# A change to a kernel

A Trainium2 kernel in Tile for eight cores. Each change is traced through the code before it is run; then its result is given, and at the end why.

## The inputs

From the reference program:

~~~python
kernel_name = 'mk_xattn_ffn_d1_seqx_r2_e02f20'
~~~

The reference program's inputs, by name, type and shape, before any split over the cores:

~~~text
x: bfloat16 [4, 1024, 1024]
ctx_512: bfloat16 [4, 1024, 256]
L0_xattn_W0: bfloat16 [8, 256, 128]
L0_xattn_a_self0: bfloat16 [8, 128]
L0_xattn_a_neigh0: bfloat16 [8, 128]
L0_xattn_b0: bfloat16 [8, 128]
L0_xattn_W1: bfloat16 [8, 1024, 128]
L0_xattn_a_self1: bfloat16 [8, 128]
L0_xattn_a_neigh1: bfloat16 [8, 128]
L0_xattn_b1: bfloat16 [8, 128]
L0_ffn_Wr: bfloat16 [1024, 1]
L0_ffn_br: bfloat16 [1]
L0_ffn_W1: bfloat16 [1024, 4096]
L0_ffn_b1: bfloat16 [4096]
L0_ffn_W2: bfloat16 [4096, 1024]
L0_ffn_b2: bfloat16 [1024]
~~~

## The kernel

This version passes the check below. Lines that stand in the diff are not repeated here, as marked.

~~~python
from contextlib import ExitStack
import numpy as np
from concourse import bass, mybir
from concourse.libnrt import PhysicalAddress, logical_to_physical_core_id, get_dma_mask_from_physical
from concourse.masks import make_identity
BF16 = mybir.dt.bfloat16
F32 = mybir.dt.float32
I32 = mybir.dt.int32
ALU = mybir.AluOpType
AF = mybir.ActivationFunctionType
AX = mybir.AxisListType
ET = mybir.EngineType
NARMS = 256
P = 128
D = 1024
EPS = 1e-5
MASK = 1e10
def input_shard_spec():
    return {}
def route(arm, rank):
    lg = arm.logical - arm.logical % 8 + rank
# ... lines 22 to 29 stand in the diff
    tab = np.zeros((8, P, 12), np.float32)
    for c in range(8):
        for t in range(4):
            n = c * 512 + t * 128 + np.arange(P)
            tab[c, :, t] = n // 64
            tab[c, :, 4 + t] = n % 64
        tab[c, :, 8:10] = (0.6 * 2.0 ** -23, 1e-30) if c % 2 else 0.0
    tab_d = nc.inline_tensor(tab, name="core_table")
    with tc.sbuf_pool(name="shared", bufs=1) as sh, tc.sbuf_pool(name="wts", bufs=1) as wp, \
            tc.sbuf_pool(name="work", bufs=1) as sb, tc.psum_pool(name="ps", bufs=1) as pp:
        f_rem = sh.tile([P, 4, D], BF16, name="f_rem")
        l_rem = sh.tile([P, 4], F32, name="l_rem")
        fx_rem = sh.tile([P, D + 10], BF16, name="fx_rem")
        r_rem = sh.tile([P, D], BF16, name="r_rem")
        rbox = sh.tile([P, 3, D + 2], BF16, name="rbox")
        inbox = [nc.dram_tensor(f"inbox{t}", [7, P, D], BF16) for t in range(4)]
        def psum(shape, dtype=F32):
            return pp.tile(shape, dtype, name="acc", tag="acc", bufs=4)
        pid = nc.sync.partition_id()
        half = pid % 2
        opid = nc.s_assert_within(pid + 1 - half * 2, 0, 7)
        stack = ExitStack()
        ep = stack.enter_context(tc.sbuf_pool(name="early", bufs=1))
        x_sb = sb.tile([P, 4, D], BF16, name="x_sb")
        def load_x(a, b):
            for k in range(2):
                nc.sync.dma_start(
                    out=x_sb[:, a:b, k * 512:(k + 1) * 512],
                    in_=x8[bass.ds(pid, 1), a * P:b * P, bass.ds((half if k == 0 else 1 - half) * 512, 512)].rearrange("c (t p) d -> p (c t) d", p=P))
        ctx_sb = ep.tile([P, 8, 256], BF16, name="ctx_sb")
        w0_sb = ep.tile([P, 2, D], BF16, name="w0_sb")
        b0_sb = ep.tile([P, 8], BF16, name="b0_sb")
        b1_sb = ep.tile([P, D], BF16, name="b1_sb")
        w1_sb = wp.tile([P, 8, 8, 128], BF16, name="w1_sb")
        w1_in = ins["L0_xattn_W1"][:, :, :].rearrange("h (p k) o -> p h (k o)", k=8)
        load_x(0, 1)
        load_x(1, 2)
        for k, i in ((0, pid), (1, opid)):
            nc.sync.dma_start(out=ctx_sb[:, 4 * k:4 * k + 4, :], in_=ctx8[bass.ds(i, 1), :, :].rearrange("c (t p) f -> p (c t) f", p=P))
        load_x(2, 4)
        for j in range(2):
            nc.sync.dma_start(out=w0_sb[:, j].rearrange("p (h o) -> p h o", h=8),
                              in_=ins["L0_xattn_W0"][:, :, :].rearrange("h (p j) o -> j p h o", j=2)[j])
        nc.sync.dma_start(out=b0_sb[:], in_=ins["L0_xattn_b0"][:, :].rearrange("h o -> (h o)").rearrange("(p k) -> p k", k=8))
        for h in range(0, 8, 4):
            nc.sync.dma_start(out=w1_sb[:, h:h + 4].rearrange("p h k o -> p h (k o)"), in_=w1_in[:, h:h + 4])
        nc.sync.dma_start(out=b1_sb[:], in_=ins["L0_xattn_b1"][:, :].rearrange("h o -> (h o)").partition_broadcast(P))
        tab_sb = wp.tile([P, 12], F32, name="tab_sb")
        nc.sync.dma_start(out=tab_sb[:], in_=tab_d[bass.ds(pid, 1), :, :].rearrange("c p f -> p (c f)"))
        wr_sb = wp.tile([P, D], BF16, name="wr_sb")
        nc.sync.dma_start(out=wr_sb[:], in_=ins["L0_ffn_Wr"][:, :].rearrange("d o -> (d o)").partition_broadcast(P))
        br_sb = wp.tile([P, 1], BF16, name="br_sb")
        nc.sync.dma_start(out=br_sb[:], in_=ins["L0_ffn_br"][:].partition_broadcast(P))
        b2_sb = wp.tile([1, D], BF16, name="b2_sb")
        nc.sync.dma_start(out=b2_sb[:], in_=ins["L0_ffn_b2"][:].unsqueeze(0))
        fb1_sb = wp.tile([16, P], BF16, name="fb1_sb")
        nc.sync.dma_start(out=fb1_sb[:], in_=ins["L0_ffn_b1"][bass.ds(half * 2048, 2048)].rearrange("(i p) -> i p", p=P))
        wf1 = wp.tile([P, 8, 2048], BF16, name="wf1")
        wf1_in = ins["L0_ffn_W1"][:, bass.ds(half * 2048, 2048)].rearrange("(k p) f -> p k f", p=P)
        wf2 = wp.tile([P, 16, D], BF16, name="wf2")
        wf2_in = ins["L0_ffn_W2"][bass.ds(half * 2048, 2048), :].rearrange("(k p) f -> p k f", p=P)
        def load_ffn(i, after):
            for dst, src, n in ((wf1, wf1_in, 2), (wf2, wf2_in, 4)):
                sl = slice(i * n, (i + 1) * n)
                nc.vector.tensor_copy(out=dst[0:1, sl, 0:1], in_=after[0:1, 0:1].unsqueeze(1).broadcast_to([1, n, 1]))
                nc.sync.dma_start(out=dst[:, sl, :], in_=src[:, sl, :])
        ident = wp.tile([P, P], BF16, name="ident")
        make_identity(nc, ident[:])
        ones_row = wp.tile([1, P], BF16, name="ones_row")
        nc.gpsimd.memset(ones_row[:], 1.0)
        mhalf = wp.tile([P, 1], F32, name="mhalf")
        nc.gpsimd.memset(mhalf[:], -0.5)
        diag8 = ep.tile([8, 8, P], BF16, name="diag8")
        nc.gpsimd.memset(diag8[:], 1.0)
        nc.gpsimd.affine_select(out=diag8[:], in_=diag8[:], pattern=[[1, 8], [0, P]], compare_op=ALU.is_equal,
                                fill=0.0, base=0, channel_multiplier=-1)
        warm = wp.tile([P, 512], BF16, name="warm")
        nc.vector.memset(warm[:], 0.0)
        tiny = wp.tile([P, 1], F32, name="tiny")
        nc.scalar.activation(out=tiny[:], in_=warm[:, 0:1], func=AF.Exp)
        def keep_warm(n, src=None):
            w_ps = psum([P, 512])
# ... lines 112 to 122 stand in the diff
                cc.wait_inc(sem, 16, acquire=[dst])
            at = sb.tile([P, 8, 512], BF16, name="at")
            f_own = sb.tile([P, 4, D], BF16, name="f_own")
            mv = wp.tile([P, 4, 2], F32, name="mv")
            mx = wp.tile([P, 4], F32, name="mx")
            sc = wp.tile([P, 4], F32, name="sc")
            ex, den, ca, hT = ([None] * 4 for _ in range(4))
            def mask(t):
                xt = x_sb[:, t, :]
# ... lines 132 to 217 stand in the diff
            ident32 = wp.tile([P, P], F32, name="ident32")
            make_identity(nc, ident32[:])
            ones32 = wp.tile([P, P], F32, name="ones32")
            nc.gpsimd.memset(ones32[:], 1.0)
            iota_s = wp.tile([P, P], F32, name="iota_s")
            nc.gpsimd.iota(iota_s[:], pattern=[[1, P]], base=0, channel_multiplier=0, allow_small_or_imprecise_dtypes=True)
            tie = wp.tile([P, 4, 512], BF16, name="tie")
            nc.gpsimd.memset(tie[:], -0.5)
            nc.gpsimd.affine_select(out=tie[:], in_=tie[:], pattern=[[-128, 4], [1, 512]], compare_op=ALU.is_ge,
                                    fill=0.5, base=0, channel_multiplier=-1)
            stack.close()
            lp = stack.enter_context(tc.sbuf_pool(name="late", bufs=1, reuse_waits="tile"))
            y_sb = lp.tile([P, 4, D], BF16, name="y_sb")
            base = lp.tile([P, 4, D], BF16, name="base")
            lg = lp.tile([P, 4], F32, name="lg")
# ... lines 233 to 239 stand in the diff
            bsc = lp.tile([P, 4], F32, name="bsc")
            bbi = lp.tile([P, 4], F32, name="bbi")
            z1 = [None] * 4
            def z1_part(t, src, j0, halves):
# ... lines 244 to 278 stand in the diff
                    r = arm.logical % 8
                    if r == 0:
                        cc.wait_inc(s_in[t], 3 * 16 + 4 * 8, acquire=[inbox[t][:, :, :]])
                    else:
                        cc.remote_dma(inbox[t][r - 1], base[:, t, :], remote_sem=s_in[t], **route(arm, 0))
                for arm in tc.SwitchCoreId([ET.SP], n=NARMS):
                    if arm.logical % 8 == 0:
                        nc.sync.dma_start(out=rows[t, 0], in_=base[:, t, :])
                        nc.sync.dma_start(out=rows[t, 1:8], in_=inbox[t][:, :, :])
            for t in range(2):
                z1[t] = psum([P, D])
                z1_part(t, f_own, 0, (0, 1))
# ... lines 291 to 364 stand in the diff
            b_ps = psum([P, D])
# ... lines 366 to 420 stand in the diff
                    done = []
                    def scatter(rows):
                        one = nc.gpsimd.indirect_dma_start(
                            out=out_rows, out_offset=bass.IndirectOffsetOnAxis(ap=rows[:, D:D + 2].bitcast(I32), axis=0),
                            in_=rows[:, 0:D], in_offset=None, bounds_check=4095, oob_is_err=False)
                        for d in done:
                            tc.declare_no_dep(one.ins, d, reason="disjoint rows")
                        done.append(one.ins)
                    scatter(r_sum[:])
                    cc.wait_inc(s_rb, 16 + 2 * 8, acquire=[rbox[:]])
                    for b in range(3):
                        scatter(rbox[:, b, :])
                elif r % 2 == 0:
                    cc.remote_dma(rbox[:, r // 2 - 1, :], r_sum[:], remote_sem=s_rb, **route(arm, 0))
            stack.close()
~~~

## The check

Each version is built for the chip and then run in the instruction-level simulator with its race detector on. The run must end, and the outputs must be finite and agree with the reference within bounds. A version can fail by a data race, a semaphore race, a deadlock, NaN or inf, wrong values, a read of memory that it has not written, or a refusal by the build. The simulator fills memory that was never written with NaN and refuses most reads of bytes that still belong to an earlier tile. Tile gives a tile its slot at its first write; tiles of one tag take their slots in the order in which the code first writes them, while other ready work may be reordered; a deadlock over slots is found when the kernel is built.

## Change 1, to the kernel above

~~~diff
--- before.py
+++ after.py
@@ -22,8 +22,14 @@
     ph = logical_to_physical_core_id(lg, arm.node_id_4 & 1, trn_type="TRN2")
     pa = PhysicalAddress.from_phys(ph)
     return dict(pid=pa.pnc, routing_id=pa.rid, dma_engine_mask=get_dma_mask_from_physical(arm.pa.phys, ph))
+class InOrder:
+    def __init__(self, tc, engine):
+        self.tc, self.engine = tc, engine
+    def __getattr__(self, name):
+        return lambda *args, **kw: self.tc.keep_in_program_order(getattr(self.engine, name)(*args, **kw))
 def kernel(tc, ins, outs):
     nc = tc.nc
+    ve, ac, pe = InOrder(tc, nc.vector), InOrder(tc, nc.scalar), InOrder(tc, nc.tensor)
     out_rows = outs[0][:, :, :].flatten_outer_dims()
     x8 = ins["x"][:, :, :].rearrange("b (h n) d -> (b h) n d", h=2)
     ctx8 = ins["ctx_512"][:, :, :].rearrange("b (h n) d -> (b h) n d", h=2)
@@ -112,11 +118,12 @@
             for _ in range(n):
                 nc.tensor.matmul(w_ps[:], lhsT=warm[:, 0:P], rhs=warm[:] if src is None else src, start=True, stop=True)
         keep_warm(20)
+        nc.vector.memset(r_rem[:], 0.0)
         dpid = nc.vector.partition_id()
         dhalf = dpid % 2
-        with tc.collective(replica_groups=[list(range(8))], sems=12,
+        with tc.collective(replica_groups=[list(range(8))], sems=13,
                            shared_outs=[f_rem[:], l_rem[:], fx_rem[:], r_rem[:], rbox[:]] + [i[:, :, :] for i in inbox]) as cc:
-            s_f, s_in, (s_l, s_fx, s_r, s_rb) = cc.sems[0:4], cc.sems[4:8], cc.sems[8:12]
+            s_f, s_in, s_r, (s_l, s_fx, s_rb) = cc.sems[0:4], cc.sems[4:8], cc.sems[8:10], cc.sems[10:13]
             def swap(dst, src, sem):
                 for arm in tc.SwitchCoreId([ET.Pool], n=NARMS):
                     cc.remote_dma(dst, src, remote_sem=sem, **route(arm, (arm.logical % 8) ^ 1))
@@ -132,86 +139,86 @@
                 tt = slice(t, t + 1)
                 st = sb.tile([P, 2, 6], F32, name="st", bufs=2)
                 for c in range(2):
-                    tc.keep_in_program_order(nc.vector.bn_stats(out=st[:, c, :], in_=xt[:, c * 512:(c + 1) * 512]))
-                nc.vector.bn_aggr(out=mv[:, t, :], in_=st[:].rearrange("p a b -> p (a b)"))
-                nc.vector.tensor_scalar(out=sc[:, tt], in0=mv[:, t, 1:2], scalar1=EPS, scalar2=None, op0=ALU.add)
+                    ve.bn_stats(out=st[:, c, :], in_=xt[:, c * 512:(c + 1) * 512])
+                ve.bn_aggr(out=mv[:, t, :], in_=st[:].rearrange("p a b -> p (a b)"))
+                ve.tensor_scalar(out=sc[:, tt], in0=mv[:, t, 1:2], scalar1=EPS, scalar2=None, op0=ALU.add)
                 nc.gpsimd.tensor_tensor(out=sc[:, tt], in0=sc[:, tt], in1=mhalf[:], op=ALU.pow)
                 m1 = ep.tile([P, 512], BF16, name="m1", bufs=2)
-                tc.keep_in_program_order(nc.vector.tensor_tensor(out=m1[:], in0=xt[:, 0:512], in1=xt[:, 512:1024], op=ALU.max))
-                nc.vector.tensor_tensor(out=m1[:, 0:256], in0=m1[:, 0:256], in1=m1[:, 256:512], op=ALU.max)
-                nc.vector.tensor_reduce(out=mx[:, tt], in_=m1[:, 0:256], axis=AX.X, op=ALU.max)
+                ve.tensor_tensor(out=m1[:], in0=xt[:, 0:512], in1=xt[:, 512:1024], op=ALU.max)
+                ve.tensor_tensor(out=m1[:, 0:256], in0=m1[:, 0:256], in1=m1[:, 256:512], op=ALU.max)
+                ve.tensor_reduce(out=mx[:, tt], in_=m1[:, 0:256], axis=AX.X, op=ALU.max)
                 dd = ep.tile([P, D], BF16, name="dd", bufs=2)
-                nc.vector.tensor_scalar(out=dd[:], in0=xt, scalar1=mx[:, tt], scalar2=MASK, op0=ALU.subtract, op1=ALU.mult)
-                ex[t] = ep.tile([P, D], BF16, name="ex", bufs=2)
-                den[t] = sb.tile([P, 1], F32, name="den", bufs=2)
-                nc.scalar.activation(out=ex[t][:], in_=dd[:], func=AF.Exp, scale=sc[:, tt], accum_out=den[t][:])
+                ve.tensor_scalar(out=dd[:], in0=xt, scalar1=mx[:, tt], scalar2=MASK, op0=ALU.subtract, op1=ALU.mult)
+                ex[t] = ep.tile([P, D], BF16, name="ex", bufs=4)
+                den[t] = sb.tile([P, 1], F32, name="den", bufs=4)
+                ac.activation(out=ex[t][:], in_=dd[:], func=AF.Exp, scale=sc[:, tt], accum_out=den[t][:])
             def spread(t):
-                nc.vector.reciprocal(out=den[t][:], in_=den[t][:])
+                ve.reciprocal(out=den[t][:], in_=den[t][:])
                 dgn = sb.tile([P, P], BF16, name="dgn", bufs=2)
-                nc.vector.tensor_scalar(out=dgn[:], in0=ident[:], scalar1=den[t][:], scalar2=None, op0=ALU.mult)
+                ve.tensor_scalar(out=dgn[:], in0=ident[:], scalar1=den[t][:], scalar2=None, op0=ALU.mult)
                 at_ps = psum([P, 8, P])
                 for j in range(8):
-                    nc.tensor.matmul(at_ps[:, j, :], lhsT=ex[t][:, j * P:(j + 1) * P], rhs=dgn[:], start=True, stop=True)
-                nc.scalar.copy(out=at[:, :, t * P:(t + 1) * P], in_=at_ps[:])
+                    pe.matmul(at_ps[:, j, :], lhsT=ex[t][:, j * P:(j + 1) * P], rhs=dgn[:], start=True, stop=True)
+                ac.copy(out=at[:, :, t * P:(t + 1) * P], in_=at_ps[:])
             def gather_ctx(t):
                 c_ps = psum([P, 2, P])
                 for f in range(2):
                     for j in range(8):
-                        nc.tensor.matmul(c_ps[:, f, :], lhsT=ctx_sb[:, j, f::2], rhs=at[:, j, t * P:(t + 1) * P], start=j == 0, stop=j == 7)
+                        pe.matmul(c_ps[:, f, :], lhsT=ctx_sb[:, j, f::2], rhs=at[:, j, t * P:(t + 1) * P], start=j == 0, stop=j == 7)
                 ca[t] = ep.tile([P, 2, P], BF16, name="ca", bufs=2)
-                nc.scalar.copy(out=ca[t][:], in_=c_ps[:])
+                ac.copy(out=ca[t][:], in_=c_ps[:])
             def hidden(t):
                 z_ps = psum([P, 8, P])
                 for c in range(2):
                     ks = slice(4 * c, 4 * c + 4)
-                    nc.tensor.matmul(z_ps[:, ks, :].rearrange("p k n -> p (k n)"), lhsT=b0_t[:], rhs=diag8[:, ks, :].rearrange("c k n -> c (k n)"),
+                    pe.matmul(z_ps[:, ks, :].rearrange("p k n -> p (k n)"), lhsT=b0_t[:], rhs=diag8[:, ks, :].rearrange("c k n -> c (k n)"),
                                      start=True, stop=False)
                     for k in range(4 * c, 4 * c + 4):
                         for f in range(2):
-                            nc.tensor.matmul(z_ps[:, k, :], lhsT=w0_sb[:, f, k::8], rhs=ca[t][:, f, :], start=False, stop=k % 4 == 3 and f == 1)
+                            pe.matmul(z_ps[:, k, :], lhsT=w0_sb[:, f, k::8], rhs=ca[t][:, f, :], start=False, stop=k % 4 == 3 and f == 1)
                 hT[t] = ep.tile([P, 8, P], BF16, name="hT", bufs=2)
                 for c in range(2):
                     ks = slice(4 * c, 4 * c + 4)
                     zf = z_ps[:, ks, :].rearrange("p k n -> p (k n)")
                     e0 = sb.tile([P, 512], F32, name="e0h", bufs=3)
-                    nc.scalar.activation(out=e0[:], in_=zf, func=AF.Exp)
-                    nc.vector.tensor_scalar(out=e0[:], in0=e0[:], scalar1=1.0, scalar2=-1.0, op0=ALU.min, op1=ALU.add)
-                    nc.vector.tensor_tensor(out=hT[t][:, ks, :].rearrange("p k n -> p (k n)"), in0=zf, in1=e0[:], op=ALU.max)
+                    ac.activation(out=e0[:], in_=zf, func=AF.Exp)
+                    ve.tensor_scalar(out=e0[:], in0=e0[:], scalar1=1.0, scalar2=-1.0, op0=ALU.min, op1=ALU.add)
+                    ve.tensor_tensor(out=hT[t][:, ks, :].rearrange("p k n -> p (k n)"), in0=zf, in1=e0[:], op=ALU.max)
             def feat(t):
                 f_ps = psum([P, D])
                 for c in range(2):
                     cs = slice(c * 512, (c + 1) * 512)
                     for k in range(8):
-                        nc.tensor.matmul(f_ps[:, cs], lhsT=hT[t][:, k, :], rhs=w1_sb[:, 4 * c:4 * c + 4, k, :], start=k == 0, stop=k == 7)
-                nc.vector.tensor_tensor(out=f_own[:, t, :], in0=f_ps[:], in1=b1_sb[:], op=ALU.add)
+                        pe.matmul(f_ps[:, cs], lhsT=hT[t][:, k, :], rhs=w1_sb[:, 4 * c:4 * c + 4, k, :], start=k == 0, stop=k == 7)
+                ve.tensor_tensor(out=f_own[:, t, :], in0=f_ps[:], in1=b1_sb[:], op=ALU.add)
             def send_feat(t):
                 swap(f_rem[:, t, :], f_own[:, t, :], s_f[t])
                 load_ffn(t, f_own[:, t, :])
+            b0_ps = psum([8, P], BF16)
+            pe.transpose(out=b0_ps[:], in_=b0_sb[:], identity=ident[:])
+            b0_t = ep.tile([8, P], BF16, name="b0_t")
             mask(0)
             mask(1)
-            b0_ps = psum([8, P], BF16)
-            nc.tensor.transpose(out=b0_ps[:], in_=b0_sb[:], identity=ident[:])
-            b0_t = ep.tile([8, P], BF16, name="b0_t")
-            nc.vector.tensor_copy(out=b0_t[:], in_=b0_ps[:])
+            ve.tensor_copy(out=b0_t[:], in_=b0_ps[:])
             spread(0)
             gather_ctx(0)
             mask(2)
             spread(1)
+            mask(3)
             hidden(0)
             gather_ctx(1)
-            mask(3)
             spread(2)
+            hidden(1)
             feat(0)
-            hidden(1)
             gather_ctx(2)
             spread(3)
             send_feat(0)
+            hidden(2)
             feat(1)
-            hidden(2)
             gather_ctx(3)
             send_feat(1)
+            hidden(3)
             feat(2)
-            hidden(3)
             send_feat(2)
             feat(3)
             send_feat(3)
@@ -233,7 +240,7 @@
             acc = lp.tile([P, 4, 8], F32, name="sums")
             swr = lp.tile([P, 2], F32, name="swr")
             junk2 = lp.tile([P, D], BF16, name="junk2", bufs=1)
-            nc.vector.tensor_scalar(out=junk2[:], in0=wr_sb[:], scalar1=1.0, scalar2=0.0, op0=ALU.mult, op1=ALU.add, accum_out=swr[:, 0:1])
+            ve.tensor_scalar(out=junk2[:], in0=wr_sb[:], scalar1=1.0, scalar2=0.0, op0=ALU.mult, op1=ALU.add, accum_out=swr[:, 0:1])
             nm = lp.tile([P, 4], F32, name="nm")
             vs = lp.tile([P, 4], F32, name="vs")
             rs = lp.tile([P, 4], F32, name="rs")
@@ -244,35 +251,43 @@
                 for c in halves:
                     cs = slice(c * 512, (c + 1) * 512)
                     for j in range(4):
-                        nc.tensor.matmul(z1[t][:, cs], lhsT=at[:, j0 + j, t * P:(t + 1) * P], rhs=src[:, j, cs],
+                        pe.matmul(z1[t][:, cs], lhsT=at[:, j0 + j, t * P:(t + 1) * P], rhs=src[:, j, cs],
                                          start=j0 + j == 0, stop=j0 + j == 7)
+            x1 = [None] * 4
             def tail(t):
                 tt = slice(t, t + 1)
                 e1 = sb.tile([P, D], F32, name="e0", bufs=2)
-                x1 = lp.tile([P, D], F32, name="x1", bufs=2)
+                x1[t] = lp.tile([P, D], F32, name="x1", bufs=2)
                 junk = lp.tile([P, D], BF16, name="junk", bufs=2)
                 for c in range(2):
                     cs = slice(c * 512, (c + 1) * 512)
-                    nc.scalar.activation(out=e1[:, cs], in_=z1[t][:, cs], func=AF.Exp)
-                    nc.vector.scalar_tensor_tensor(out=e1[:, cs], in0=e1[:, cs], scalar=1.0,
+                    ac.activation(out=e1[:, cs], in_=z1[t][:, cs], func=AF.Exp)
+                for c in range(2):
+                    cs = slice(c * 512, (c + 1) * 512)
+                    ve.scalar_tensor_tensor(out=e1[:, cs], in0=e1[:, cs], scalar=1.0,
                                                    in1=x_sb[:, t, bass.ds((dhalf if c == 0 else 1 - dhalf) * 512, 512)], op0=ALU.min, op1=ALU.add)
-                    nc.vector.scalar_tensor_tensor(out=x1[:, cs], in0=z1[t][:, cs], scalar=0.0, in1=e1[:, cs], op0=ALU.max, op1=ALU.add,
+                    ve.scalar_tensor_tensor(out=x1[t][:, cs], in0=z1[t][:, cs], scalar=0.0, in1=e1[:, cs], op0=ALU.max, op1=ALU.add,
                                                    accum_out=acc[:, t, c:c + 1])
-                    nc.scalar.activation(out=junk[:, cs], in_=x1[:, cs], func=AF.Square, accum_out=acc[:, t, 2 + c:3 + c])
-                    nc.vector.scalar_tensor_tensor(out=junk2[:, cs], in0=x1[:, cs], scalar=1.0, in1=wr_sb[:, cs], op0=ALU.mult, op1=ALU.mult,
+                    ac.activation(out=junk[:, cs], in_=x1[t][:, cs], func=AF.Square, accum_out=acc[:, t, 2 + c:3 + c])
+                    ve.scalar_tensor_tensor(out=junk2[:, cs], in0=x1[t][:, cs], scalar=1.0, in1=wr_sb[:, cs], op0=ALU.mult, op1=ALU.mult,
                                                    accum_out=acc[:, t, 4 + c:5 + c])
-                nc.vector.tensor_scalar(out=nm[:, tt], in0=acc[:, t, 0:1], scalar1=acc[:, t, 1:2], scalar2=-1.0 / D, op0=ALU.add, op1=ALU.mult)
-                nc.vector.tensor_scalar(out=acc[:, t, 6:7], in0=nm[:, tt], scalar1=nm[:, tt], scalar2=EPS, op0=ALU.mult, op1=ALU.subtract)
-                nc.vector.tensor_tensor(out=vs[:, tt], in0=acc[:, t, 2:3], in1=acc[:, t, 3:4], op=ALU.add)
-                nc.vector.scalar_tensor_tensor(out=vs[:, tt], in0=vs[:, tt], scalar=1.0 / D, in1=acc[:, t, 6:7], op0=ALU.mult, op1=ALU.subtract)
+                ve.tensor_scalar(out=nm[:, tt], in0=acc[:, t, 0:1], scalar1=acc[:, t, 1:2], scalar2=-1.0 / D, op0=ALU.add, op1=ALU.mult)
+                ve.tensor_scalar(out=acc[:, t, 6:7], in0=nm[:, tt], scalar1=nm[:, tt], scalar2=EPS, op0=ALU.mult, op1=ALU.subtract)
+                ve.tensor_tensor(out=vs[:, tt], in0=acc[:, t, 2:3], in1=acc[:, t, 3:4], op=ALU.add)
+                ve.scalar_tensor_tensor(out=vs[:, tt], in0=vs[:, tt], scalar=1.0 / D, in1=acc[:, t, 6:7], op0=ALU.mult, op1=ALU.subtract)
+                ve.tensor_scalar(out=vs[:, tt], in0=vs[:, tt], scalar1=EPS, scalar2=None, op0=ALU.max)
                 nc.gpsimd.tensor_tensor(out=rs[:, tt], in0=vs[:, tt], in1=mhalf[:], op=ALU.pow)
-                nc.vector.tensor_tensor(out=acc[:, t, 7:8], in0=acc[:, t, 4:5], in1=acc[:, t, 5:6], op=ALU.add)
-                nc.vector.scalar_tensor_tensor(out=acc[:, t, 7:8], in0=nm[:, tt], scalar=swr[:, 0:1], in1=acc[:, t, 7:8], op0=ALU.mult, op1=ALU.add)
-                nc.vector.scalar_tensor_tensor(out=lg[:, tt], in0=acc[:, t, 7:8], scalar=rs[:, tt], in1=br_sb[:], op0=ALU.mult, op1=ALU.add)
-                nc.vector.tensor_scalar(out=bsc[:, tt], in0=rs[:, tt], scalar1=1.0, scalar2=None, op0=ALU.add)
-                nc.vector.tensor_scalar(out=bbi[:, tt], in0=nm[:, tt], scalar1=rs[:, tt], scalar2=-1.0, op0=ALU.mult, op1=ALU.add)
-                nc.vector.tensor_scalar(out=y_sb[:, t, :], in0=x1[:], scalar1=nm[:, tt], scalar2=rs[:, tt], op0=ALU.add, op1=ALU.mult)
-                nc.scalar.activation(out=base[:, t, :], in_=x1[:], func=AF.Identity, scale=bsc[:, tt], bias=bbi[:, tt])
+                ve.tensor_tensor(out=acc[:, t, 7:8], in0=acc[:, t, 4:5], in1=acc[:, t, 5:6], op=ALU.add)
+                ve.scalar_tensor_tensor(out=acc[:, t, 7:8], in0=nm[:, tt], scalar=swr[:, 0:1], in1=acc[:, t, 7:8], op0=ALU.mult, op1=ALU.add)
+                ve.scalar_tensor_tensor(out=lg[:, tt], in0=acc[:, t, 7:8], scalar=rs[:, tt], in1=br_sb[:], op0=ALU.mult, op1=ALU.add)
+            def y_rows(t):
+                tt = slice(t, t + 1)
+                ve.tensor_scalar(out=y_sb[:, t, :], in0=x1[t][:], scalar1=nm[:, tt], scalar2=rs[:, tt], op0=ALU.add, op1=ALU.mult)
+            def base_rows(t):
+                tt = slice(t, t + 1)
+                ve.tensor_scalar(out=bsc[:, tt], in0=rs[:, tt], scalar1=1.0, scalar2=None, op0=ALU.add)
+                ve.tensor_scalar(out=bbi[:, tt], in0=nm[:, tt], scalar1=rs[:, tt], scalar2=-1.0, op0=ALU.mult, op1=ALU.add)
+                ac.activation(out=base[:, t, :], in_=x1[t][:], func=AF.Identity, scale=bsc[:, tt], bias=bbi[:, tt])
             def ship_base(t):
                 rows = out_rows.rearrange("(s t p) d -> t s p d", t=4, p=P)
                 for arm in tc.SwitchCoreId([ET.Pool], n=NARMS):
@@ -291,74 +306,82 @@
             z1_part(0, f_rem, 4, (0, 1))
             tail(0)
             z1_part(1, f_rem, 4, (0, 1))
+            y_rows(0)
+            base_rows(0)
             tail(1)
+            ship_base(0)
             z1[2] = psum([P, D])
             z1_part(2, f_own, 0, (0, 1))
             z1_part(2, f_rem, 4, (0, 1))
+            y_rows(1)
+            base_rows(1)
             tail(2)
-            ship_base(0)
+            ship_base(1)
             z1[3] = psum([P, D])
             for c in range(2):
                 z1_part(3, f_own, 0, (c,))
                 z1_part(3, f_rem, 4, (c,))
+            y_rows(2)
+            base_rows(2)
             tail(3)
             swap(l_rem[:], lg[:], s_l)
             nlg = lp.tile([P, 4], F32, name="nlg")
-            nc.vector.tensor_scalar(out=nlg[:], in0=lg[:], scalar1=-1.0, scalar2=None, op0=ALU.mult)
+            ve.tensor_scalar(out=nlg[:], in0=lg[:], scalar1=-1.0, scalar2=None, op0=ALU.mult)
             lgq = lp.tile([P, 4], F32, name="lgq")
-            nc.vector.scalar_tensor_tensor(out=lgq[:], in0=lg[:], scalar=-1.0, in1=lg[:], op0=ALU.mult, op1=ALU.max)
-            nc.vector.tensor_scalar(out=lgq[:], in0=lgq[:], scalar1=tab_sb[:, 8:9], scalar2=None, op0=ALU.mult)
-            nc.vector.scalar_tensor_tensor(out=lgq[:], in0=lg[:], scalar=tab_sb[:, 9:10], in1=lgq[:], op0=ALU.subtract, op1=ALU.subtract)
+            ve.scalar_tensor_tensor(out=lgq[:], in0=lg[:], scalar=-1.0, in1=lg[:], op0=ALU.mult, op1=ALU.max)
+            ve.tensor_scalar(out=lgq[:], in0=lgq[:], scalar1=tab_sb[:, 8:9], scalar2=None, op0=ALU.mult)
+            ve.scalar_tensor_tensor(out=lgq[:], in0=lg[:], scalar=tab_sb[:, 9:10], in1=lgq[:], op0=ALU.subtract, op1=ALU.subtract)
             sg = lp.tile([P, 4], F32, name="sg")
             q = lp.tile([P, 2, 4], F32, name="q")
             def logit_row(src, name):
                 dg = lp.tile([P, 4, P], F32, name=name)
-                nc.vector.tensor_tensor(out=dg[:], in0=ident32[:].unsqueeze(1).broadcast_to([P, 4, P]),
+                ve.tensor_tensor(out=dg[:], in0=ident32[:].unsqueeze(1).broadcast_to([P, 4, P]),
                                         in1=src[:].unsqueeze(2).broadcast_to([P, 4, P]), op=ALU.mult)
                 row = psum([P, 512])
-                nc.tensor.matmul(row[:], lhsT=ones32[:], rhs=dg[:].rearrange("p a b -> p (a b)"), start=True, stop=True)
+                pe.matmul(row[:], lhsT=ones32[:], rhs=dg[:].rearrange("p a b -> p (a b)"), start=True, stop=True)
                 return row
             row = logit_row(lg, "dg0")
+            y_rows(3)
             row_sb = lp.tile([P, 512], F32, name="row_sb")
-            nc.scalar.copy(out=row_sb[:], in_=row[:])
+            ac.copy(out=row_sb[:], in_=row[:])
             for t in range(4):
                 tt = slice(t, t + 1)
                 junk = lp.tile([P, D], BF16, name="junk", bufs=2)
-                nc.scalar.activation(out=junk[:, 0:512], in_=row[:], func=AF.Sign, bias=nlg[:, tt], accum_out=sg[:, tt])
-                nc.vector.scalar_tensor_tensor(out=junk2[:, 0:512], in0=row_sb[:], scalar=lg[:, tt], in1=tie[:, t, :],
+                ac.activation(out=junk[:, 0:512], in_=row[:], func=AF.Sign, bias=nlg[:, tt], accum_out=sg[:, tt])
+                ve.scalar_tensor_tensor(out=junk2[:, 0:512], in0=row_sb[:], scalar=lg[:, tt], in1=tie[:, t, :],
                                                op0=ALU.is_equal, op1=ALU.mult, accum_out=q[:, 0, tt])
+            base_rows(3)
             cols5 = lp.tile([P, 4, 5], BF16, name="cols5")
             left = lp.tile([P, 4], F32, name="left")
-            nc.vector.tensor_copy(out=cols5[:, :, 0], in_=lg[:])
-            nc.vector.tensor_tensor(out=left[:], in0=lg[:], in1=cols5[:, :, 0], op=ALU.subtract)
-            nc.vector.tensor_copy(out=cols5[:, :, 1], in_=left[:])
-            nc.vector.tensor_tensor(out=cols5[:, :, 2], in0=left[:], in1=cols5[:, :, 1], op=ALU.subtract)
-            nc.vector.tensor_copy(out=cols5[:, :, 3], in_=tab_sb[:, 0:4])
-            nc.vector.tensor_copy(out=cols5[:, :, 4], in_=tab_sb[:, 4:8])
+            ve.tensor_copy(out=cols5[:, :, 0], in_=lg[:])
+            ve.tensor_tensor(out=left[:], in0=lg[:], in1=cols5[:, :, 0], op=ALU.subtract)
+            ve.tensor_copy(out=cols5[:, :, 1], in_=left[:])
+            ve.tensor_tensor(out=cols5[:, :, 2], in0=left[:], in1=cols5[:, :, 1], op=ALU.subtract)
+            ve.tensor_copy(out=cols5[:, :, 3], in_=tab_sb[:, 0:4])
+            ve.tensor_copy(out=cols5[:, :, 4], in_=tab_sb[:, 4:8])
             rk = lp.tile([P, 4], F32, name="rk")
-            nc.vector.tensor_scalar(out=rk[:], in0=sg[:], scalar1=0.5, scalar2=256.0, op0=ALU.mult, op1=ALU.add)
-            nc.vector.tensor_tensor(out=rk[:], in0=rk[:], in1=q[:, 0, :], op=ALU.add)
+            ve.tensor_scalar(out=rk[:], in0=sg[:], scalar1=0.5, scalar2=256.0, op0=ALU.mult, op1=ALU.add)
+            ve.tensor_tensor(out=rk[:], in0=rk[:], in1=q[:, 0, :], op=ALU.add)
             row = logit_row(l_rem, "dg1")
             keep_warm(6)
             sel = lp.tile([P, 4, P], BF16, name="sel")
             for t in range(4):
                 tt = slice(t, t + 1)
-                nc.vector.tensor_scalar(out=junk2[:, 512:1024], in0=row[:], scalar1=lgq[:, tt], scalar2=0.0,
+                ve.tensor_scalar(out=junk2[:, 512:1024], in0=row[:], scalar1=lgq[:, tt], scalar2=0.0,
                                         op0=ALU.is_gt, op1=ALU.add, accum_out=q[:, 1, tt])
-                nc.vector.tensor_scalar(out=sel[:, t, :], in0=iota_s[:], scalar1=q[:, 1, tt], scalar2=rk[:, tt],
+                ve.tensor_scalar(out=sel[:, t, :], in0=iota_s[:], scalar1=q[:, 1, tt], scalar2=rk[:, tt],
                                         op0=ALU.subtract, op1=ALU.is_equal)
-            ship_base(1)
             fx_own = lp.tile([P, D + 10], BF16, name="fx_own")
             sc_ps = psum([P, 5])
             for t in range(4):
-                nc.tensor.matmul(sc_ps[:], lhsT=sel[:, t, :], rhs=cols5[:, t, :], start=t == 0, stop=t == 3)
+                pe.matmul(sc_ps[:], lhsT=sel[:, t, :], rhs=cols5[:, t, :], start=t == 0, stop=t == 3)
             fx_ps = psum([P, 8, P])
             for k in range(8):
                 for t in range(4):
-                    nc.tensor.matmul(fx_ps[:, k, :], lhsT=y_sb[:, t, k * P:(k + 1) * P], rhs=sel[:, t, :], start=t == 0, stop=t == 3)
-            nc.vector.tensor_copy(out=fx_own[:, D:D + 10].bitcast(F32), in_=sc_ps[:])
-            nc.scalar.copy(out=fx_own[:, 512:1024], in_=fx_ps[:, 4:8, :].rearrange("p a b -> p (a b)"))
-            nc.vector.tensor_copy(out=fx_own[:, 0:512], in_=fx_ps[:, 0:4, :].rearrange("p a b -> p (a b)"))
+                    pe.matmul(fx_ps[:, k, :], lhsT=y_sb[:, t, k * P:(k + 1) * P], rhs=sel[:, t, :], start=t == 0, stop=t == 3)
+            ve.tensor_copy(out=fx_own[:, D:D + 10].bitcast(F32), in_=sc_ps[:])
+            ac.copy(out=fx_own[:, 512:1024], in_=fx_ps[:, 4:8, :].rearrange("p a b -> p (a b)"))
+            ve.tensor_copy(out=fx_own[:, 0:512], in_=fx_ps[:, 0:4, :].rearrange("p a b -> p (a b)"))
             swap(fx_rem[:], fx_own[:], s_fx)
             ship_base(2)
             ship_base(3)
@@ -366,55 +389,58 @@
             for c in range(2):
                 cs = slice(c * 512, (c + 1) * 512)
                 for t in range(4):
-                    nc.tensor.matmul(b_ps[:, cs], lhsT=sel[:, t, :], rhs=base[:, t, cs], start=t == 0, stop=t == 3)
+                    pe.matmul(b_ps[:, cs], lhsT=sel[:, t, :], rhs=base[:, t, cs], start=t == 0, stop=t == 3)
             bs = lp.tile([P, D], F32, name="bs")
-            nc.vector.tensor_copy(out=bs[:], in_=b_ps[:])
+            ve.tensor_copy(out=bs[:], in_=b_ps[:])
             fb1_ps = psum([P, 16], BF16)
-            nc.tensor.transpose(out=fb1_ps[:], in_=fb1_sb[:], identity=ident[0:16, 0:16])
+            pe.transpose(out=fb1_ps[:], in_=fb1_sb[:], identity=ident[0:16, 0:16])
             fb1 = lp.tile([P, 16], F32, name="fb1")
-            nc.vector.tensor_copy(out=fb1[:], in_=fb1_ps[:])
+            ve.tensor_copy(out=fb1[:], in_=fb1_ps[:])
             b2h = lp.tile([1, D], BF16, name="b2h")
-            nc.vector.tensor_scalar(out=b2h[:], in0=b2_sb[:], scalar1=0.5, scalar2=None, op0=ALU.mult)
+            ve.tensor_scalar(out=b2h[:], in0=b2_sb[:], scalar1=0.5, scalar2=None, op0=ALU.mult)
             fx = lp.tile([P, 8, P], BF16, name="fx")
-            nc.vector.tensor_tensor(out=fx[:].rearrange("p a b -> p (a b)"), in0=fx_own[:, 0:D], in1=fx_rem[:, 0:D], op=ALU.add)
+            ve.tensor_tensor(out=fx[:].rearrange("p a b -> p (a b)"), in0=fx_own[:, 0:D], in1=fx_rem[:, 0:D], op=ALU.add)
             scs = lp.tile([P, 5], F32, name="scs")
-            nc.vector.tensor_tensor(out=scs[:], in0=fx_own[:, D:D + 10].bitcast(F32), in1=fx_rem[:, D:D + 10].bitcast(F32), op=ALU.add)
+            ve.tensor_tensor(out=scs[:], in0=fx_own[:, D:D + 10].bitcast(F32), in1=fx_rem[:, D:D + 10].bitcast(F32), op=ALU.add)
             ls = lp.tile([P, 1], F32, name="ls")
-            nc.vector.tensor_scalar(out=ls[:], in0=scs[:, 0:1], scalar1=scs[:, 1:2], scalar2=scs[:, 2:3], op0=ALU.add, op1=ALU.add)
+            ve.tensor_scalar(out=ls[:], in0=scs[:, 0:1], scalar1=scs[:, 1:2], scalar2=scs[:, 2:3], op0=ALU.add, op1=ALU.add)
             top_ps = psum([P, 1])
-            nc.tensor.matmul(top_ps[:], lhsT=ones32[0:1, :], rhs=ls[0:1, :], start=True, stop=True)
+            pe.matmul(top_ps[:], lhsT=ones32[0:1, :], rhs=ls[0:1, :], start=True, stop=True)
             ntop = lp.tile([P, 1], F32, name="ntop")
-            nc.vector.tensor_scalar(out=ntop[:], in0=top_ps[:], scalar1=-1.0, scalar2=None, op0=ALU.mult)
+            ve.tensor_scalar(out=ntop[:], in0=top_ps[:], scalar1=-1.0, scalar2=None, op0=ALU.mult)
             es = lp.tile([P, 1], F32, name="es")
-            nc.scalar.activation(out=es[:], in_=ls[:], func=AF.Exp, bias=ntop[:])
+            ac.activation(out=es[:], in_=ls[:], func=AF.Exp, bias=ntop[:])
             tot_ps = psum([P, 1])
-            nc.tensor.matmul(tot_ps[:], lhsT=ones32[:], rhs=es[:], start=True, stop=True)
+            pe.matmul(tot_ps[:], lhsT=ones32[:], rhs=es[:], start=True, stop=True)
             rw = lp.tile([P, 1], F32, name="rw")
-            nc.vector.reciprocal(out=rw[:], in_=tot_ps[:])
-            nc.vector.tensor_tensor(out=rw[:], in0=rw[:], in1=es[:], op=ALU.mult)
+            ve.reciprocal(out=rw[:], in_=tot_ps[:])
+            ve.tensor_tensor(out=rw[:], in0=rw[:], in1=es[:], op=ALU.mult)
             r_sum = lp.tile([P, D + 2], BF16, name="r_sum")
-            nc.vector.scalar_tensor_tensor(out=r_sum[:, D:D + 2].bitcast(I32), in0=scs[:, 3:4], scalar=64.0, in1=scs[:, 4:5],
+            ve.scalar_tensor_tensor(out=r_sum[:, D:D + 2].bitcast(I32), in0=scs[:, 3:4], scalar=64.0, in1=scs[:, 4:5],
                                            op0=ALU.mult, op1=ALU.add)
             hid = lp.tile([P, 16, P], BF16, name="hid")
             o_ps = psum([P, D])
-            for c in range(2):
-                cs = slice(c * 512, (c + 1) * 512)
-                nc.tensor.matmul(o_ps[:, cs], lhsT=ones_row[:], rhs=b2h[:, cs], start=True, stop=False)
             for g in range(2):
                 g_ps = psum([P, 8, P])
                 for q8 in range(8):
                     i = g * 8 + q8
                     for k in range(8):
-                        nc.tensor.matmul(g_ps[:, q8, :], lhsT=wf1[:, k, i * P:(i + 1) * P], rhs=fx[:, k, :], start=k == 0, stop=k == 7)
-                    nc.scalar.activation(out=hid[:, i, :], in_=g_ps[:, q8, :], func=AF.Gelu, bias=fb1[:, i:i + 1])
-            for i in range(16):
-                for c in range(2):
-                    cs = slice(c * 512, (c + 1) * 512)
-                    nc.tensor.matmul(o_ps[:, cs], lhsT=hid[:, i, :], rhs=wf2[:, i, cs], start=False, stop=i == 15)
+                        pe.matmul(g_ps[:, q8, :], lhsT=wf1[:, k, i * P:(i + 1) * P], rhs=fx[:, k, :], start=k == 0, stop=k == 7)
+                    ac.activation(out=hid[:, i, :], in_=g_ps[:, q8, :], func=AF.Gelu, bias=fb1[:, i:i + 1])
             r_own = lp.tile([P, D], BF16, name="r_own")
-            nc.vector.scalar_tensor_tensor(out=r_own[:], in0=o_ps[:], scalar=rw[:], in1=bs[:], op0=ALU.mult, op1=ALU.add)
-            swap(r_rem[:], r_own[:], s_r)
-            nc.vector.tensor_tensor(out=r_sum[:, 0:D], in0=r_own[:], in1=r_rem[:], op=ALU.add)
+            for c in range(2):
+                cs = slice(c * 512, (c + 1) * 512)
+                pe.matmul(o_ps[:, cs], lhsT=ones_row[:], rhs=b2h[:, cs], start=True, stop=False)
+                for i in range(16):
+                    pe.matmul(o_ps[:, cs], lhsT=hid[:, i, :], rhs=wf2[:, i, cs], start=False, stop=i == 15)
+                ve.scalar_tensor_tensor(out=r_own[:, cs], in0=o_ps[:, cs], scalar=rw[:], in1=bs[:, cs], op0=ALU.mult, op1=ALU.add)
+                for arm in tc.SwitchCoreId([ET.Pool], n=NARMS):
+                    r = arm.logical % 8
+                    if r % 2:
+                        cc.remote_dma(r_rem[:, cs], r_own[:, cs], remote_sem=s_r[c], **route(arm, r - 1))
+                    else:
+                        cc.wait_inc(s_r[c], 16, acquire=[r_rem[:, cs]])
+                ve.tensor_tensor(out=r_sum[:, cs], in0=r_own[:, cs], in1=r_rem[:, cs], op=ALU.add)
             for arm in tc.SwitchCoreId([ET.Pool], n=NARMS):
                 r = arm.logical % 8
                 if r == 0:
~~~

### Trace

1. The diff in order, no judgement.
- `InOrder` with `ve, ac, pe`: wraps each vector, scalar and tensor call made through them in `tc.keep_in_program_order`.
- `nc.vector.memset(r_rem[:], 0.0)` before the collective; sems 12 to 13, `s_r` becomes two.
- `mask`, `spread`, `gather_ctx`, `hidden`, `feat`: pinned; `ex` bufs 2 to 4, `den` bufs 2 to 4.
- `b0_ps` transpose moved ahead of `mask(0)`; the schedule of stages is permuted.
- `tail`: both exponentials first, `x1` kept in a list, a clamp on `vs`; `y_rows` and `base_rows` split off; `ship_base(0)` and `(1)` moved.
- `o_ps`: halves computed one after the other; the exchange goes one way, odd to even, by halves.

2. Semaphores. `cc.sems[0:4], cc.sems[4:8], cc.sems[8:10], cc.sems[10:13]` gives 4+4+2+3 = 13, matching `sems=13`. The last slice unpacks into `s_l, s_fx, s_rb`. No index is shared.

3. Do the pins deadlock over PSUM? Tag `acc` has 4 slots; the largest tile is [P, 1024] F32, 4 KiB or two banks, so all eight banks are used. The trace takes tile n to need tile n-4 released, which is enough: with every tile up to n-4 released, at most three of the four slots are held. First writes early on: w, b0, at0, c0, at1, z0, c1, at2, z(1), f0, c2, at3, z(2), f1, c3, z(3), f2, f3.
- at1 needs w: only matmuls write it, all issued earlier.
- z0 needs b0, read by `ve.tensor_copy(out=b0_t[:]...)`, which stands before `spread(0)`.
- f0 needs z0, last read inside `hidden(0)`. c2 needs c1, read in `gather_ctx(1)`. f1 needs f0, read at the end of `feat(0)`. z(3) needs at3, read in `spread(3)`. f3 needs f1.
Each release stands earlier in the text than the write that needs it, so following the text on three engines closes no cycle.

4. The later tiles: z1[0], z1[1], z1[2] (needs f2), z1[3] (f3), row0 (z1[0]), row1 (z1[1]), w (z1[2]), sc (z1[3]), fx (row0), b (row1), fb1 (w), top (sc), tot (fx), g0 (b), g1 (fb1), o (top). `o_ps` is named before the `g` loop but first written after it, so its slot comes after g1. top needs `sc_ps`, copied into `fx_own[:, D:D + 10]` earlier. row1 is last read in the `sel` loop, before `b_ps`. All releases lie behind.

5. SBUF tags under the pins. `hT` has 2: `hidden(2)` needs hT[0], read by `feat(0)`, which is placed before it; `hidden(3)` needs hT[1], and `feat(1)` precedes it. `ca` has 2: ca[2] needs ca[0], read by `hidden(0)`; ca[3] needs ca[1], read by `hidden(1)` before `gather_ctx(3)`. `dd`, `m1` and `dgn` are each consumed inside the stage that writes them. `ex` and `den` have four slots for four tiles.

6. Does `x1`, bufs=2, outlive its slot now that its readers are in other functions? `tail(2)` writes x1[2] into x1[0]'s slot; `y_rows(0)` and `base_rows(0)` stand before `tail(1)`. x1[3] needs x1[1]; `y_rows(1)`, `base_rows(1)` stand before `tail(2)`. x1[3] itself is read by `y_rows(3)` and `base_rows(3)`, with no fifth x1 tile. The list index names the right tile each time.

7. Space. `ex` adds 4096 bytes to `early`, `den` 64 to `work`. Bytes with 32-byte rounding: shared 18528, weights about 93696, work about 39680, early about 32032: 183936 together. In the late phase `early` is replaced by about 57216: 209120. The usable space is about 208 KiB, about 212,800, leaving about 3,700. The late pool itself has not grown.

8. Every reader after its writer? `y_rows(t)` and `base_rows(t)` read `nm`, `rs` and x1[t] from `tail(t)`. `bsc`, `bbi` are written just before `ac.activation`. y_sb[3] is written before the `fx_ps` matmuls; base[3] before `ship_base(3)` and `b_ps`. `ship_base(0)` follows `base_rows(0)`, and `ship_base(1)` follows `base_rows(1)`. Covered.

9. Can Pool hang with `ship_base` moved? Core 0 waits `3 * 16 + 4 * 8` on `s_in[t]`; the others send after their own base[t], which needs only the feature swap. The order of swaps and shipments is the same text on every core, and a sender's arm has no wait. Pool's `pow` in `tail(2)` may stand behind core 0's wait, a delay only.

10. Numerics of `tail`. acc6 = nm² - EPS and vs = E[x²] - nm² + EPS; `op0=ALU.max` with EPS changes it only if the variance rounds below zero. Exponentials of both halves write separate `e1` halves.

11. `o_ps` halves. c=0 fills columns 0-511, one 2 KiB bank: start, then 16 matmuls, stop at i=15. c=1 does the same in the second bank. The Trainium skill (PSUM) states that a starting matmul clears bits only in its own bank, so half 0 survives. The vector read of bank 0 during matmuls into bank 1 is on a different bank. `hid` is complete, as the whole `g` loop precedes.

12. The one-way exchange. Odd r: `cc.remote_dma(r_rem[:, cs], r_own[:, cs], remote_sem=s_r[c], **route(arm, r - 1))`; even r: `cc.wait_inc(s_r[c], 16, acquire=[r_rem[:, cs]])`. Counts: rank 1 to 0, 3 to 2, 5 to 4, 7 to 6, one DMA of 16 per semaphore, the amount `swap` waits for between the same pairs. Two semaphores keep half 1's increments from filling half 0's wait, the hazard the Trainium skill (DMA) describes for a shared semaphore.

13. Odd cores execute `ve.tensor_tensor(out=r_sum[:, cs], ... in1=r_rem[:, cs])` with no arrival. Are those bytes unwritten? The memset fills them with zero, so the sum is finite. Is the odd r_sum used? Only `r == 0` and `elif r % 2 == 0` read it, so it is discarded. `in0` of the even sums is both halves' own values; the total is the same as before.

14. Could the remote write on an even core race with the memset? The memset stands before `tc.collective`, whose `shared_outs` names `r_rem[:]`; peers wait for a collective's ready signals. The exact entry code is unprinted, but the write is a declared access to a shared buffer preceding the entry. Half 0's sum reads bytes 0-1023 while half 1 arrives in 1024-2047: disjoint. Vector's wait on half 0 holds up half 1 on the even core only; the odd sender waits for nobody, so no cycle.

15. Builder check: `InOrder` passes whatever each call returns to `keep_in_program_order`, including `transpose` and fp32 `matmul`. Its body is not printed; nothing shown refuses it.

16. Weighing: slots, space, counts and readers all close. The riskiest new access is the unreceived read of `r_rem` on odd cores, closed by `nc.vector.memset(r_rem[:], 0.0)` and by the arms that ignore odd r_sum. Left over are the pin call's handling of return values and the ordering at collective entry. The forecast is a pass.

Verdict before the run: it passes the check (chance of passing: 75 in 100).

### Result

The version passed the check.

## Why change 1 passed

A near version read memory that it had not written, or went out of bounds:

~~~text
concourse.bass_interp.WorkerFailure: Worker process crashed during simulation: 2 (exit code 1), 4 (exit code 1), 6 (exit code 1), 8 (exit code 1)
Worker 2 raised RuntimeError: Attempt to read data for sbuf tensor r_rem_109 (id: 9) accessed memory that's uninitialized
(The other workers' errors are in this exception's `raised`, and on stderr.)
~~~

From that version to this one:

~~~diff
--- before.py
+++ after.py
@@ -119,4 +119,5 @@
                 nc.tensor.matmul(w_ps[:], lhsT=warm[:, 0:P], rhs=warm[:] if src is None else src, start=True, stop=True)
         keep_warm(20)
+        nc.vector.memset(r_rem[:], 0.0)
         dpid = nc.vector.partition_id()
         dhalf = dpid % 2
~~~

The change makes the last exchange one-way. `swap(r_rem[:], r_own[:], s_r)` used to fill `r_rem` on every core. Now an odd rank only sends, `cc.remote_dma(r_rem[:, cs], r_own[:, cs], ...)`, and its partner's `cc.wait_inc(s_r[c], 16, acquire=[r_rem[:, cs]])` announces an arrival only on even ranks. The sum stands after the join and runs on all eight cores: `ve.tensor_tensor(out=r_sum[:, cs], in0=r_own[:, cs], in1=r_rem[:, cs], op=ALU.add)`. The join of the arms pads an odd rank's count up to the 16 that the even arm announces, so the sum there is not held and does run. A padded count writes no bytes, so on an odd rank the exchange puts nothing into `r_rem`.

The line that keeps this right is `nc.vector.memset(r_rem[:], 0.0)`. The near version lacks only that line, and the simulator reported `r_rem_109` "accessed memory that's uninitialized". Four workers crashed, 2, 4, 6 and 8; counted from 1 these are likely ranks 1, 3, 5 and 7.

The rule, from the check and the message, is that a vector read of bytes never written fails even when the result is discarded. The odd sum is discarded: `r_sum` is used only under `r == 0` and `elif r % 2 == 0`. On even ranks the arriving halves replace the zeros. The memset stands before the collective that shares `r_rem`; the run, with its race detector, reported no conflict.

On a chip. No chip run of this version is shown, and a pass in the simulator leaves that open.

The trace in hindsight. Step 13 decided it: it asked whether the odd cores' bytes were unwritten and closed that with the memset, as the near version's run confirms.

Step 9 is false in "may stand behind core 0's wait, a delay only": `cc.wait_inc` by default only declares a count and holds no engine, so Pool's `pow` is not behind it; later accesses to `inbox[t]` wait.

The sums of step 7 recount correctly: 183936, 209120, about 3,700 left. The slot chains of steps 3 and 4 also hold.

Step 14 rested on collective entry code that is not printed, and step 15 on the body of `keep_in_program_order`. The pass settles both for the simulator.

To carry over. When a two-way exchange becomes one-way, check on the cores that no longer receive whether code after the join still reads the receive buffer, and which line writes those bytes first, even if the result is thrown away.
